# A change to a kernel

A Trainium2 kernel in raw Bass. Each change is traced through the code before it is run; then its result is given, and at the end why.

## The inputs

The reference program's inputs, by name, type and shape:

~~~text
L0_attn_x: float32 [1, 8192, 512]
L0_attn_W_qkv: float32 [512, 1536]
L0_attn_b_qkv: float32 [1536]
L0_attn_W_out: float32 [512, 512]
L0_attn_b_out: float32 [512]
L0_ffn_w_gate: int32 [1536, 512]
L0_ffn_w_up: int32 [1536, 512]
L0_ffn_w_down: int32 [512, 1536]
L0_c: float32 [1, 512]
L0_wmod: float32 [512, 3072]
~~~

## The kernel

This version passes the check below. Parts that the changes do not touch are left out, as marked.

~~~python
from collections import namedtuple
from contextlib import ExitStack
import numpy as np
import concourse.bass as bass
from concourse import mybir
F32 = mybir.dt.float32
F32R = mybir.dt.float32r
I32 = mybir.dt.int32
ALU = mybir.AluOpType
ACT = mybir.ActivationFunctionType
AX = mybir.AxisListType
P = 128
# ... lines 13 to 18 left out
HPC = P // E
GT = 4
GN = GT * P
# ... lines 22 to 28 left out
Q_SCALE = float(E) ** -0.5
EXACT = 1024.0
SA, CA, SB, CB = range(4)
# ... lines 32 to 36 left out
Signals = namedtuple("Signals", "wide_ready wd_in xt_ps xf_ready a_ready y_gated y_ready y_out xr_ready state_ready ktok_ready op_ready pj_ready part_out b_ready sum_made b_high")
Shared = namedtuple("Shared", "xg xf h_hi h_lo ring b_hi b_lo full wd silu_sum saved gate h y x_res gb_row pairs sums dn")
# ... lines 39 to 51 left out
def build(nc, x, w_qkv, b_qkv, b_cols, w_out, b_out, c_vec, c_row, w_mod, w_mod_t, ffn_words, out):
    top = ExitStack()
    with top:
        def sem(name):
            return top.enter_context(nc.semaphore(name))
# ... lines 57 to 65 left out
        mod_col = sbuf(top, "mod_col", [P, 4, C])
# ... lines 67 to 78 left out
        xt_hi, xt_lo = [None, None], [None, None]
        kt, qt, v, r_den = [None, None], [None, None], [None, None], [None, None]
        for i in range(2):
            xt_hi[i] = sbuf(top, f"xt_hi{i}", [P, C, GN], F32R)
# ... lines 83 to 114 left out
        attn, att, shared = attention(nc, top, sem, sbuf, psum, ident, gb_dram, mod_col, half_neg, w_hi, w_lo, xt_hi, xt_lo,
# ... lines 116 to 118 left out
        ffn = feed_forward(sem, later, ident, mod_col, half_neg, norm, gb_dram, parts, att, shared, x_mid, out)
# ... lines 120 to 149 left out
def attention(nc, s, sem, sbuf, psum, ident, gb_dram, mod_col, half_neg, w_hi, w_lo, xt_hi, xt_lo, ga_row,
# ... lines 151 to 157 left out
    xf = sbuf(s, "xf", [P, 2, GN])
# ... lines 159 to 169 left out
    sc = psum(s, "sc", [P, HPC, 512])
    num = psum(s, "num", [P, 512])
    state = psum(s, "state", [P, 512])
    y_bank, turn_bank, den_bank, x_bank = (sc[:, i, :] for i in range(HPC))
# ... lines 174 to 177 left out
    const_done, pool_chain, c_ready, mod_ready, bias_ready = (
        sem("const_done"), sem("pool_chain"), sem("c_ready"), sem("mod_ready"), sem("bias_ready"))
    col_ready, ga_copied, ga_chain, ga_ready = (sem("col_ready"), sem("ga_copied"), sem("ga_chain"), sem("ga_ready"))
# ... lines 181 to 183 left out
    xt_ps, xf_ready, xt_hi_done, xt_lo_done = sem("xt_ps"), sem("xf_ready"), sem("xt_hi_done"), sem("xt_lo_done")
# ... lines 185 to 206 left out
    b_lo = [[(xt_hi[0], xt_lo[0], xt_hi[1], xt_lo[1])[i // C][:, i % C, :] for i in (2 * op, 2 * op + 1)] for op in range(7)]
# ... lines 208 to 217 left out
    shared = Shared([xg[:, t, :] for t in range(GT)] + [z[:, i, :] for z in (z_exp, z_relu) for i in range(2)],
                    [xf[:, 0, :], xf[:, 1, :], r_den[0][:, 0, :], r_den[0][:, 1, :]],
# ... lines 220 to 224 left out
                    [sc[:, 2, :], sc[:, 3, :]], [pj[:, 0, :], pj[:, 1, :]],
                    [num[:, :], sc[:, 0, :], sc[:, 1, :], state[:, :]])
    raw_qk = [buf[:, :, :].rearrange("p c n -> p (c n)").rearrange("p (k n) -> p k n", k=2) for buf in (kt[1], qt[1])]
    raw_v, raw_o = v[1], r_den[1]
    wt_sa, wt_ca, wt_sb, wt_cb = kt[0], qt[0], v[0], r_den[0]
    wm_late = (kt[1], qt[1])
    late_bank = tuple(sc[:, i, :] for i in range(2))
# ... lines 232 to 240 left out
    def sync(sp, first_loads):
        def load_group(g):
            wait(sp, xt_ps, C * g)
# ... lines 244 to 288 left out
        load_turned(2, SB_MOD, wt_sb)
        load_turned(3, CB_MOD, wt_cb)
# ... lines 291 to 298 left out
        def group(g, parity):
# ... lines 300 to 303 left out
            else:
# ... lines 305 to 307 left out
                sp.wait_ge(xt_ps, C * (NG + half))
# ... lines 309 to 334 left out
    def gpsimd(pool, low):
# ... lines 336 to 338 left out
        def q_times_sum(g, parity, c):
# ... lines 340 to 342 left out
            pool.tensor_tensor(out=prod[:, :], in0=k_sum[:, c % 2, :], in1=qt[parity][:, c, :],
                               op=ALU.mult).then_inc(prod_ready, 1)
# ... lines 345 to 352 left out
        def add_bias(tile, slot, uses):
            wait(pool, xr_in[slot], 16 * (uses + 1))
            pool.tensor_tensor(out=x_res[:, slot, :], in0=x_res[:, slot, :], in1=gabo_row[:, :],
                               op=ALU.add).then_inc(xr_ready, 1)
        def residual(tile, slot):
            wait(pool, xr_ready, tile + 1)
            wait(pool, y_gated, tile + 1)
            pool.tensor_tensor(out=x_res[:, slot, :], in0=y[:, :], in1=x_res[:, slot, :],
                               op=ALU.add).then_inc(y_ready, 1)
        def make_parts(g, parity, k):
# ... lines 363 to 365 left out
            pool.tensor_tensor(out=a22, in0=a21, in1=a22, op=ALU.add).then_inc(unit_made, 1)
# ... lines 367 to 407 left out
        pool.wait_ge(col_ready, 2)
        pool.tensor_scalar(ga_sign[:, :], ga_row[:, :], 0.0, 2.0, ALU.is_ge, ALU.mult).then_inc(ga_chain, 1)
        pool.wait_ge(ga_chain, 1)
        pool.tensor_scalar(ga_sign[:, :], ga_sign[:, :], -1.0, None, ALU.add).then_inc(ga_chain, 1)
        pool.wait_ge(ga_chain, 2)
        pool.tensor_tensor(out=ga_row[:, :], in0=ga_row[:, :], in1=ga_sign[:, :], op=ALU.mult).then_inc(ga_chain, 1)
# ... lines 414 to 416 left out
        pool.tensor_tensor(out=ga_row[:, :], in0=ga_row[:, :], in1=ga_sign[:, :], op=ALU.mult).then_inc(ga_ready, 1)
        pool.wait_ge(ga_ready, 1)
        pool.wait_ge(bo_in, 16)
        pool.tensor_tensor(out=gabo_row[:, :], in0=gabo_row[:, :], in1=ga_row[:, :], op=ALU.mult).then_inc(ga_ready, 1)
# ... lines 421 to 457 left out
                q_times_sum(n, other, 3)
            last_bias(g, 3)
            if not isinstance(g, int):
                make_parts(g, parity, 1)
            if ahead:
                prod_low(n, 3)
            last_residual(g, 3)
            a_low(g * GT + 3)
        groups(pool, 2, NG - 2, group)
        add_bias(NG * GT - 1, 1, NG * 2 - 1)
        def last_tile():
            residual(NG * GT - 1, 1)
        return last_tile
    def scalar(act, high):
        def evacuate(g, i, bank):
            c, to = i, (x_full[T1] + x_full[T4])[i]
            if g > NG:
                c, to = (0, 2, 1, 3)[i], (xf[:, 0, :], x_full[B22][0], xf[:, 1, :], x_full[B22][1])[i]
            act.wait_ge(pj_ready, (g - 1) * UNITS)
            act.wait_ge(xt_ps, g * C + i + 1)
            act.wait_ge(xt_lo_done, NG * C)
            act.activation(to, bank, ACT.Identity, bias=mod_col[:, SB, c:c + 1],
                           scale=mod_col[:, CB, c:c + 1]).then_inc(xf_ready, 1)
        def xt_full(g, c, bank):
            if isinstance(g, int) and g == NG:
                return evacuate(g, c, bank)
            wait(act, xt_ps, g * C + c + 1)
            wait(act, xt_lo_done, g * C + c - 1)
            act.activation(xf[:, c % 2, :], bank, ACT.Identity, bias=mod_col[:, SA, c:c + 1],
                           scale=mod_col[:, CA, c:c + 1]).then_inc(xf_ready, 1)
        def xt_high(g, parity, c):
            if isinstance(g, int) and g == NG:
                return
            wait(act, xf_ready, g * C + c + 1)
            act.activation(xt_hi[parity][:, c, :], xf[:, c % 2, :], ACT.Copy).then_inc(xt_hi_done, 1)
        def exp_relu(g, n):
            kind, c = unit_of(n)
            bias, scale = qk_bias[:, 1 - kind, c:c + 1], (1.0, Q_SCALE)[kind]
            wait(act, pj_ready, g * UNITS + n + 1)
            wait(act, phi_ready, g * 2 * C + n - 1)
            act.activation(z_exp[:, n % 2, :], pj[:, n % 2, :], ACT.Relu, bias=qk_neg[:, 1 - kind, c:c + 1],
                           scale=-scale).then_inc(below_ready, 1)
            act.activation(z_relu[:, n % 2, :], pj[:, n % 2, :], ACT.Relu, bias=bias, scale=scale).then_inc(relu_ready, 1)
            wait(act, below_ready, g * 2 * C + n + 1)
            act.activation(z_exp[:, n % 2, :], z_exp[:, n % 2, :], ACT.Exp, scale=-1.0).then_inc(exp_ready, 1)
        def prod_high(g, c):
            wait(act, prod_ready, g * C + c + 1)
            wait(act, den_ps, g * C + c)
            act.activation(prod_hi[:, :], prod[:, :], ACT.Copy).then_inc(prod_hi_ready, 1)
        def den_out(g, parity, c, bank):
            wait(act, den_ps, g * C + c + 1)
            act.activation(r_den[parity][:, c, :], bank, ACT.Copy, bias=EPS_DEN).then_inc(den_ready, 1)
        def k_rows(tile):
            wait(act, kt_ps, tile + 1)
            wait(act, state_ready, tile)
            act.activation(k_tok[:, :], turn_bank_of(tile), ACT.Copy).then_inc(ktok_ready, 1)
        def state_out(tile):
            wait(act, state_ready, tile + 1)
            act.activation(kv_diag[:, :, :].rearrange("p c f -> p (c f)"), state[:, :], ACT.Copy).then_inc(kv_ready, 1)
        def a_high(tile):
            wait(act, a_ready, tile + 1)
            wait(act, op_ready, tile)
            act.activation(a_hi[:, :], a_t[:, :], ACT.Copy).then_inc(a_hi_ready, 1)
        def unit_to_float(g, parity, k):
            wait(act, most_ready, g * 3 + (2 * k - 4))
            buf = r_den[1 - parity][:, 2 + k, :]
            act.activation(buf, buf.bitcast(I32), ACT.Copy).then_inc(unit_float[k], 1)
        def down_to_float(g, parity):
            wait(act, most_ready, g * 3 + (-3))
            buf = r_den[1 - parity][:, 1, :]
            act.activation(buf, buf.bitcast(I32), ACT.Copy).then_inc(down_float, 1)
        def high_part(raw_w, i, at, hi_done, k):
            act.wait_ge(w_in[i], 16)
            act.activation(w_hi[:, k, at:at + D], raw_w[:, k, :], ACT.Copy).then_inc(hi_done, 1)
        act.dma_start(xg[:, :, :], x_groups[0, :, :, :]).then_inc(x_in, 16)
        act.wait_ge(c_in, 32)
        act.activation(silu_row[:, :], silu_row[:, :], ACT.Silu).then_inc(c_ready, 1)
        act.activation(c_col[:, :], c_col[:, :], ACT.Silu).then_inc(c_ready, 1)
        for k in range(C):
            act.wait_ge(w_in[k // 2], 16)
# ... lines 538 to 545 stand in the diff
        exp_relu(0, 0)
        exp_relu(0, 1)
        exp_relu(0, 2)
        prod_high(0, 0)
        exp_relu(0, 3)
        high_part(raw_o, 3, WO, o_hi, 0)
        exp_relu(0, 4)
        high_part(raw_o, 3, WO, o_hi, 1)
        exp_relu(0, 5)
        high_part(raw_o, 3, WO, o_hi, 2)
        act.wait_ge(col_ready, 2)
        den_out(0, 0, 0, num[:, :])
        prod_high(0, 1)
        exp_relu(0, 6)
        high_part(raw_o, 3, WO, o_hi, 3)
        act.wait_ge(late_mm, 1)
        act.activation(ga_row[:, :], late_bank[0], ACT.Copy).then_inc(ga_copied, 1)
        exp_relu(0, 7)
        den_out(0, 0, 1, num[:, :])
        prod_high(0, 2)
        act.wait_ge(late_mm, 2)
        act.activation(gb_row[:, :], late_bank[1], ACT.Copy).then_inc(gb_ready, 1)
        for c in range(2):
            xt_full(1, c, sc[:, c + 2, :])
            xt_high(1, 1, c)
        den_out(0, 0, 2, num[:, :])
        prod_high(0, 3)
        for c in range(2, C):
            xt_full(1, c, sc[:, c - 2, :])
            xt_high(1, 1, c)
        den_out(0, 0, 3, num[:, :])
        def group(g, parity):
            ahead = not isinstance(g, int) or g + 1 < NG
            two_ahead = not isinstance(g, int) or g + 2 <= NG
            n = g + 1
            other = 1 - parity
            last = isinstance(g, int) and g == NG - 1
            if ahead:
                exp_relu(n, 0)
                exp_relu(n, 1)
            k_rows(g * GT)
            a_high(g * GT)
            if ahead:
                exp_relu(n, 2)
            state_out(g * GT)
            if last:
                for op in (B11, B21):
                    for k in range(2):
                        high(0, op, k)
            if ahead:
                prod_high(n, 0)
                exp_relu(n, 3)
                exp_relu(n, 4)
                den_out(n, other, 0, den_bank)
            k_rows(g * GT + 1)
            if ahead:
                prod_high(n, 1)
            a_high(g * GT + 1)
            if not isinstance(g, int):
                unit_to_float(g, parity, 0)
                down_to_float(g, parity)
            if ahead:
                exp_relu(n, 5)
            state_out(g * GT + 1)
            if ahead:
                exp_relu(n, 6)
                exp_relu(n, 7)
                if not isinstance(g, int):
                    act.wait_ge(down_out, g * 16 + (-16))
                den_out(n, other, 1, den_bank)
                prod_high(n, 2)
            if two_ahead:
                xt_full(g + 2, 0, x_bank)
                xt_high(g + 2, parity, 0)
            k_rows(g * GT + 2)
            if last:
                evacuate(NG + 1, 0, sc[:, 3, :])
                evacuate(NG + 1, 1, sc[:, 1, :])
            a_high(g * GT + 2)
            if two_ahead:
                xt_full(g + 2, 1, x_bank)
                xt_high(g + 2, parity, 1)
# ... lines 628 to 635 left out
            if two_ahead:
                xt_full(g + 2, 2, x_bank)
                xt_high(g + 2, parity, 2)
            if not last:
                k_rows(g * GT + 3)
            if last:
                for op in (B22, T1, T2, T4):
                    high(0, op, 0)
                evacuate(NG + 1, 2, sc[:, 3, :])
            a_high(g * GT + 3)
            if last:
                evacuate(NG + 1, 3, sc[:, 1, :])
# ... lines 648 to 653 left out
            if two_ahead:
                xt_full(g + 2, 3, x_bank)
                xt_high(g + 2, parity, 3)
# ... lines 657 to 659 left out
    def vector(dve, sum_of, low):
# ... lines 661 to 665 left out
        def norm_var(g):
            wait(dve, ln_chain, 2 * g + 1)
            wait(dve, xn_ready, g)
            if not isinstance(g, int):
                dve.sem_inc(dve_passed, 1)
# ... lines 671 to 674 left out
            dve.tensor_scalar(var_eps[:, 0:GT], mean_var[:, 0:GT, 1], EPS_LN, None, ALU.add).then_inc(var_ready, 1)
        def norm_x(g):
            wait(dve, rstd_ready, g + 1)
            for t in range(GT):
                ins = dve.tensor_scalar(xg[:, t, :], xg[:, t, :], mean_var[:, t, 0:1], rstd[:, t:t + 1],
                                        ALU.subtract, ALU.mult)
            ins.then_inc(xn_ready, 1)
        def xt_low(g, parity, c):
            if isinstance(g, int) and g == NG:
                return
            wait(dve, xt_hi_done, g * C + c + 1)
            dve.tensor_tensor(out=xt_lo[parity][:, c, :], in0=xf[:, c % 2, :],
                              in1=xt_hi[parity][:, c, :].bitcast(F32), op=ALU.subtract).then_inc(xt_lo_done, 1)
        def feature(g, parity, n):
            kind, c = unit_of(n)
            to = (kt, qt)[kind][parity]
            wait(dve, exp_ready, g * 2 * C + n + 1)
            dve.scalar_tensor_tensor(to[:, c, :], z_relu[:, n % 2, :], EPS_FEAT, z_exp[:, n % 2, :],
                                     ALU.add, ALU.add).then_inc(phi_ready, 1)
            if kind == 0:
                wait(dve, phi_ready, g * 2 * C + n + 1)
                wait(dve, prod_ready, g * C + c - 1)
                first = isinstance(g, int) and g == 0
                wait(dve, past_ready, (g - 1) * C + c + 1)
                dve.tensor_tensor_scan(k_sum[:, c % 2, :], to[:, c, :], to[:, c, :],
                                       0.0 if first else k_past[:, c:c + 1],
                                       ALU.add, ALU.bypass).then_inc(ksum_ready, 1)
                wait(dve, ksum_ready, g * C + c + 1)
                dve.tensor_copy(k_past[:, c:c + 1], k_sum[:, c % 2, GN - 1:GN]).then_inc(past_ready, 1)
        def v_rows(g, parity, t):
            wait(dve, pj_ready, g * UNITS + 2 * C + t + 1)
            dve.tensor_tensor(out=v[parity][:, t, :], in0=pj[:, t % 2, :], in1=bv_row[:, :],
                              op=ALU.add).then_inc(v_ready, 1)
        def recip(g, parity, c):
            wait(dve, den_ready, g * C + c + 1)
            dve.reciprocal(r_den[parity][:, c, :], r_den[parity][:, c, :]).then_inc(rden_ready, 1)
        def mask(tile):
            wait(dve, sc_ready, tile + 1)
            for h in range(HPC):
                dve.tensor_tensor(out=probs[:, h, :].rearrange("p (c i) -> p c i", c=C),
                                  in0=sc[:, h, :].rearrange("p (c i) -> p c i", c=C),
                                  in1=causal[:, :].rearrange("p (a i) -> p a i", a=1).broadcast_to([P, C, P]),
                                  op=ALU.mult).then_inc(probs_ready, 1)
        def divide(tile, g, parity, t):
            wait(dve, num_ready, tile + 1)
            wait(dve, rden_ready, (g + 1) * C)
            wait(dve, a_lo_ready, tile)
            dve.tensor_tensor(out=a_t[:, :].rearrange("p (c i) -> p c i", c=C),
                              in0=num[:, :].rearrange("p (c i) -> p c i", c=C),
                              in1=r_den[parity][:, :, t * P:(t + 1) * P], op=ALU.mult).then_inc(a_ready, 1)
        def gate_y(tile):
            wait(dve, op_ready, tile + 1)
            if isinstance(tile, int) and tile == 0:
                dve.wait_ge(ga_ready, 2)
            wait(dve, y_ready, tile)
            dve.tensor_tensor(out=y[:, :], in0=y_bank_of(tile), in1=ga_row[:, :],
                              op=ALU.mult).then_inc(y_gated, 1)
        def gate_last(g, t):
            tile = g * GT + t - 1
            if not isinstance(tile, int) or tile >= 0:
                gate_y(tile)
        def word_size(i, slot, words, landed):
            wait(dve, *landed)
            dve.tensor_reduce(most[:, slot:slot + 1], words.bitcast(I32), AX.X, ALU.max,
                              apply_absolute_value=True).then_inc(most_ready, 1)
            wait(dve, most_ready, i + 2)
            wait(dve, most_merged, i + 1)
            dve.tensor_tensor(out=most_of_all[:, :], in0=most_of_all[:, :], in1=most[:, slot:slot + 1],
                              op=ALU.max).then_inc(most_merged, 1)
        chain = [0]
        def link(ins):
            chain[0] += 1
            ins.then_inc(late_chain, 1)
            dve.wait_ge(late_chain, chain[0])
        def modulation_column(i, wt, row):
            dve.wait_ge(wt_in[i], 16)
            for c in range(C):
                ins = dve.tensor_tensor_reduce(junk[:, :], wt[:, c, :], silu_row[:, :], 1.0, 0.0, ALU.mult, ALU.add,
                                               mod_col[:, row, c:c + 1])
                link(ins)
        dve.memset(half_neg[:, :], -0.5)
        link(dve.memset(head_diag[:, :], 0.0))
        for h in range(HPC):
            ins = dve.memset(head_diag[h * E:(h + 1) * E, h * E:(h + 1) * E], 1.0)
        link(ins)
        dve.tensor_copy(head_ones[:, :], head_diag[:, :])
        dve.memset(ones[:, :], 1.0)
        dve.memset(most[:, :], 0.0).then_inc(most_ready, 1)
        dve.memset(most_of_all[:, :], 0.0).then_inc(most_merged, 1)
        dve.memset(kv_diag[:, :, :], 0.0).then_inc(init_done, 1)
        norm_stats(0)
        norm_var(0)
        dve.wait_ge(c_ready, 1)
        modulation_column(0, wt_sa, SA)
        norm_x(0)
        modulation_column(1, wt_ca, CA)
        dve.tensor_scalar(mod_col[:, CA, :], mod_col[:, CA, :], 1.0, None, ALU.add).then_inc(mod_ready, 1)
        dve.wait_ge(qkb_in, 16)
        link(dve.tensor_scalar(qk_bias[:, 0, :], qk_bias[:, 0, :], Q_SCALE, None, ALU.mult))
        dve.tensor_scalar(qk_neg[:, :, :], qk_bias[:, :, :], -1.0, None, ALU.mult).then_inc(bias_ready, 1)
        dve.wait_ge(const_done, 2)
        dve.wait_ge(c_ready, 2)
        for k in range(C):
            ins = dve.tensor_scalar(c_bc[:, k, :], causal[:, :], 0.0, c_col[:, k:k + 1], ALU.mult, ALU.add)
        ins.then_inc(c_bc_ready, 1)
        for k in range(C):
# ... lines 781 to 794 stand in the diff
        feature(0, 0, 4)
# ... lines 796 to 814 stand in the diff
            two_ahead = not isinstance(g, int) or g + 2 <= NG
            n = g + 1
            other = 1 - parity
            last = isinstance(g, int) and g == NG - 1
            checked = isinstance(g, int) and g == NG - 2
            if checked:
                dve.wait_ge(most_merged, 3 * HB + 1)
                dve.tensor_scalar(beyond[:, :], most_of_all[:, :], EXACT, None, ALU.is_gt).then_inc(beyond_ready, 1)
            if not isinstance(g, int) or g > 0:
                v_rows(g, parity, 3)
            mask(g * GT)
            recip(g, parity, 3)
            if ahead:
                feature(n, other, 0)
            gate_last(g, 0)
            divide(g * GT, g, parity, 0)
            if checked:
                dve.wait_ge(beyond_ps, 1)
                dve.tensor_scalar(wide[:, :], x_bank[0:1, 0:1], 0.5, None, ALU.is_gt).then_inc(wide_ready, 1)
            if ahead:
                feature(n, other, 1)
            if two_ahead or last:
                norm_stats(g + 2)
                norm_var(g + 2)
            mask(g * GT + 1)
            if ahead:
                feature(n, other, 2)
                feature(n, other, 3)
            gate_last(g, 1)
            if not isinstance(g, int):
                word_size(g * 3 + (-6), 0, r_den[other][:, 2, :], (unit_in[0], g * 16 + (-16)))
                word_size(g * 3 + (-5), 1, r_den[other][:, 1, :], (down_in, g * 16 + (-16)))
            divide(g * GT + 1, g, parity, 1)
            if two_ahead or last:
                norm_x(g + 2)
            if ahead:
                feature(n, other, 4)
            mask(g * GT + 2)
            if ahead:
                feature(n, other, 5)
                recip(n, other, 0)
                feature(n, other, 6)
            gate_last(g, 2)
            divide(g * GT + 2, g, parity, 2)
            if two_ahead:
                xt_low(g + 2, parity, 0)
            if not isinstance(g, int):
                word_size(g * 3 + (-4), 2, r_den[other][:, 3, :], (unit_in[1], g * 16 + (-16)))
            if ahead:
                feature(n, other, 7)
            if two_ahead:
                xt_low(g + 2, parity, 1)
            if last:
                for op in (T1, T2, T3, T4):
                    sum_of(0, op, 0)
            if ahead:
                v_rows(n, other, 0)
            mask(g * GT + 3)
            if ahead:
                recip(n, other, 1)
                v_rows(n, other, 1)
            gate_last(g, 3)
            divide(g * GT + 3, g, parity, 3)
            if two_ahead:
                xt_low(g + 2, parity, 2)
            if ahead:
                v_rows(n, other, 2)
            if two_ahead:
                xt_low(g + 2, parity, 3)
            if ahead:
                recip(n, other, 2)
            if last:
                for op in (T1, T2, B22):
                    low(0, op, 0)
                for op in (T1, T2, T3, T4):
                    sum_of(0, op, 1)
                for op in (T1, T2, B22):
                    low(0, op, 1)
        groups(dve, 2, NG - 2, group)
        def last_tile():
            gate_y(NG * GT - 1)
        return last_tile
    def tensor(pe):
        def x_turn(g, c, bank):
            wait(pe, xn_ready, g + 1)
            wait(pe, xf_ready, g * C + c - (C if isinstance(g, int) and g < 2 else 0))
            for t in range(GT):
                mm = pe.transpose(bank[:, t * P:(t + 1) * P], xg[:, t, c * P:(c + 1) * P], ident[:, :])
            mm.then_inc(xt_ps, 1)
        def turn_second(i, bank):
# ... lines 905 to 908 left out
            mm.then_inc(xt_ps, 1)
        def project(g, parity, u):
# ... lines 911 to 922 left out
            for i, (hi_w, hi_x, k) in enumerate(passes):
                w = w_hi if hi_w else w_lo
                xt = (xt_hi if hi_x else xt_lo)[parity]
                if first and hi_w and hi_x:
                    pe.wait_ge(qk_hi, k + 1)
                    pe.wait_ge(xt_hi_done, k + 1)
# ... lines 929 to 945 left out
        def scores(tile, g, parity, t):
# ... lines 947 to 954 left out
            if not isinstance(g, int) or g + 2 <= NG:
                wait(pe, xf_ready, (g + 2) * C + (0, 0, 0, 2)[t])
            else:
                wait(pe, xf_ready, (NG + 1) * C + (0, 0, 0, 2)[t])
            cols = slice(t * P, (t + 1) * P)
            for c in range(C):
                for h in range(HPC):
                    rows = slice(h * E, (h + 1) * E)
                    mm = pe.matmul(sc[:, h, c * P:(c + 1) * P], kt[parity][rows, c, cols], qt[parity][rows, c, cols],
# ... lines 964 to 1007 left out
        def gate_products(i):
            pe.wait_ge(wm_late_in[i], 16)
            pe.wait_ge(xf_ready, C)
# ... lines 1011 to 1016 left out
        for c in range(C):
            x_turn(0, c, sc[:, c, :])
        for u in range(UNITS):
# ... lines 1020 to 1030 left out
            if u == 8:
                x_turn(1, 0, sc[:, 2, :])
                x_turn(1, 1, sc[:, 3, :])
            if u == 10:
                pe.wait_ge(ga_copied, 1)
                x_turn(1, 2, sc[:, 0, :])
                pe.wait_ge(gb_ready, 1)
                x_turn(1, 3, sc[:, 1, :])
# ... lines 1039 to 1045 left out
        def rest(g, parity, t):
# ... lines 1047 to 1069 left out
            if not ahead and t >= 2:
                pe.wait_ge(probs_ready, (tile + 1) * HPC)
                turn_second(2 * t - 4, sc[:, 3, :])
            numerators(tile, g, parity, t)
            if not ahead and t >= 2:
                turn_second(2 * t - 3, sc[:, 1, :])
# ... lines 1076 to 1111 left out
    signals = Signals(wide_ready, wd_in, xt_ps, xf_ready, a_ready, y_gated, y_ready, y_out, xr_ready, state_ready, ktok_ready, op_ready,
                      pj_ready, part_out + made_out, b_ready, sum_made, b_high)
    return Programs(sync, gpsimd, scalar, vector, tensor), signals, shared
def feed_forward(sem, later, ident, mod_col, half_neg, norm, gb_dram, parts, att, shared, x_mid, out):
    stats, mean_var, var_eps, rstd = norm[1:5]
    xg, xf, h_hi, h_lo, (blocks, filled), b_hi, b_lo, full, wd, total, saved, gate, h, y, x_res, gb_row, xs, sums, dn = shared
# ... lines 1118 to 1124 left out
    xt_ps, xf_ready = sem("fxt_ps"), sem("fxf_ready")
# ... lines 1126 to 1142 left out
    def operand(G, op, k):
        if isinstance(G, int) and G == 0:
            return full[{B11: T1, B21: T4}.get(op, op)][k]
        return {B11: xf[0], B21: xf[2], B22: xf[3]}.get(op, full[op][k]) if k == 0 else full[op][k]
    def wait_turned(eng, G, k, which):
        if isinstance(G, int) and G == 0:
            eng.wait_ge(att.xf_ready, (NG + 1) * C + (0, 0, 2 * k + 1, 2 * k + 2)[which])
        else:
            wait(eng, xf_ready, G * 8 + (4 * k + which - 7))
# ... lines 1152 to 1161 left out
    def sync(sp):
# ... lines 1163 to 1167 left out
        def load_x(G):
            if isinstance(G, int) and G == 1:
                sp.wait_ge(att.xt_ps, (NG + 2) * C)
            else:
                wait(sp, xt_ps, (G - 1) * 8)
# ... lines 1173 to 1216 left out
    def gpsimd(pool):
# ... lines 1218 to 1228 left out
        def residual(G, i):
            wait(pool, y_gated, G * 16 + (i + 1))
            wait(pool, xr_in[i % 4], G * 64 + 16 * (i // 4 + 1))
            pool.tensor_tensor(out=x_res[i % 4], in0=y[i % 2], in1=x_res[i % 4], op=ALU.add).then_inc(y_ready, 1)
# ... lines 1233 to 1257 left out
    def scalar(act):
# ... lines 1259 to 1267 left out
        def evacuate(G, i, bank):
            k, which = divmod(i, 4)
            c = (k, k + 2, k, k + 2)[which]
            wait(act, xt_ps, G * 8 + (i - 7))
# ... lines 1272 to 1278 left out
            to = xf[(0, 2, 1, 3)[which]] if k == 0 else (full[B11][1], full[B21][1], xf[1], full[B22][1])[which]
            act.activation(to, bank, ACT.Identity, bias=mod_col[:, SB, c:c + 1],
                           scale=mod_col[:, CB, c:c + 1]).then_inc(xf_ready, 1)
# ... lines 1282 to 1293 left out
        def silu1(G, q):
            wait(act, c11_ready, G * HB + (q + 1))
            wait(act, h1_ready, G * HB + q)
            act.activation(gate[0], c11, ACT.Silu, scale=W_SCALE).then_inc(g1_ready, 1)
        def silu2(G, q):
# ... lines 1299 to 1302 left out
            act.activation(gate[1], c12, ACT.Silu, scale=W_SCALE).then_inc(g2_ready, 1)
# ... lines 1304 to 1361 left out
    def vector(dve):
        def sum_of(G, op, k):
            a, b, c, d = xf if k == 0 else (full[B11][1], xf[1], full[B21][1], full[B22][1])
            if isinstance(G, int) and G == 0:
                a, b, c, d = full[T1][k], xf[k], full[T4][k], full[B22][k]
# ... lines 1367 to 1383 left out
        def norm_var(G):
            wait(dve, ln_chain, G * 5 + (-1))
            if not isinstance(G, int):
                dve.sem_inc(dve_passed, 1)
# ... lines 1388 to 1391 left out
            dve.tensor_scalar(var_eps[:, :], mean_var[:, :, 1], EPS_LN, None, ALU.add).then_inc(var_ready, 1)
        def norm_x(G, pair):
            wait(dve, rstd_ready, G)
            for t in (2 * pair, 2 * pair + 1):
                ins = dve.tensor_scalar(xg[t], xg[t], mean_var[:, t, 0:1], rstd[:, t:t + 1], ALU.subtract, ALU.mult)
            ins.then_inc(xn_ready, 1)
        def add_c11(G, q):
# ... lines 1399 to 1401 left out
            dve.tensor_tensor(out=c11, in0=sums[0], in1=s12, op=ALU.add).then_inc(c11_ready, 1)
        def add_c12(G, q):
# ... lines 1404 to 1406 left out
            dve.tensor_tensor(out=c12, in0=sums[1], in1=s12, op=ALU.add).then_inc(c12_ready, 1)
        def add_c22(G, q):
            wait(dve, p7_ps, G * HB + (q + 1))
            wait(dve, s5_ready, G * HB + (q + 1))
            dve.tensor_tensor(out=c22, in0=xs[q % 2], in1=s5, op=ALU.add).then_inc(c22_ready, 1)
        def times_gate1(G, q):
# ... lines 1413 to 1415 left out
            dve.tensor_tensor(out=h[0], in0=xs[q % 2], in1=gate[0], op=ALU.mult).then_inc(h1_ready, 1)
        def times_gate2(G, q):
# ... lines 1418 to 1420 left out
            dve.tensor_tensor(out=h[1], in0=c22, in1=gate[1], op=ALU.mult).then_inc(h2_ready, 1)
        def gate_y(G, i):
# ... lines 1423 to 1426 left out
            dve.tensor_tensor(out=y[i % 2], in0=dn[i % 4], in1=gb_row[:, :], op=ALU.mult).then_inc(y_gated, 1)
        sign, size = xf[2], xf[3]
        def clamp_sizes():
            dve.wait_ge(gb_in, 16)
            dve.tensor_scalar(sign, gb_row[:, :], 0.0, 2.0, ALU.is_ge, ALU.mult)
            dve.scalar_tensor_tensor(size, gb_row[:, :], -1.0, gb_row[:, :], ALU.mult, ALU.max).then_inc(gb_chain, 1)
        def clamp_signs():
# ... lines 1434 to 1436 left out
            dve.scalar_tensor_tensor(gb_row[:, :], sign, -1.0, size, ALU.add, ALU.mult).then_inc(gb_chain, 1)
        def clamp_scales():
            dve.wait_ge(gb_chain, 3)
            dve.tensor_scalar(gb_row[:, :], gb_row[:, :], W_SCALE, W_SCALE, ALU.mult, ALU.mult).then_inc(gb_done, 1)
# ... lines 1441 to 1514 left out
    def tensor(pe, exact, last_projection):
# ... lines 1516 to 1528 left out
        def p1(G, q):
            wait(pe, ring_in[q % 4], G * 48 + 16 * (q // 4 + 1))
            wait(pe, h1_ready, G * HB + (q - 1))
            if isinstance(G, int) and G == 0 and q == 1:
                pe.wait_ge(att.xf_ready, (NG + 2) * C)
# ... lines 1534 to 1556 left out
        def down(G, i, blocks_of):
            half, t = divmod(i, FT)
            if blocks_of[0] == 0:
                wait(pe, y_gated, G * 16 + (i - 3))
                if isinstance(G, int) and G == 0 and i < 4:
                    pe.wait_ge(att.y_gated, NG * GT)
                    pe.wait_ge(att.xf_ready, (NG + 2) * C)
# ... lines 1564 to 1574 left out
        def turn(G, i, bank):
# ... lines 1576 to 1580 left out
            mm.then_inc(xt_ps, 1)
# ... lines 1582 to 1589 left out
        def body(G):
# ... lines 1591 to 1593 left out
            for half in range(2):
# ... lines 1595 to 1604 left out
                if half and ahead:
                    wait(pe, xf_ready, G * 8 + 1)
                down(G, i, range(4))
                p7(G, first + 5)
                if half and ahead:
                    wait(pe, xf_ready, G * 8 + 2)
                down(G, i + 1, range(4))
                p4(G, first + 5)
                if half and ahead:
# ... lines 1614 to 1619 left out
                    wait(pe, xf_ready, G * 8 + 4)
# ... lines 1621 to 1679 left out
~~~

## The check

Each version is built for the chip and then run in the instruction-level simulator with its race detector on. The run must end, and the outputs must be finite and agree with the reference within bounds. A version can fail by a data race, a semaphore race, a deadlock, NaN or inf, wrong values, a read of memory that it has not written, or a refusal by the build. The simulator fills memory that was never written with NaN and refuses most reads of bytes that still belong to an earlier tile. The race detector takes semaphore waits and drains, with what follows from them, as order. Queue order serves between TensorE's matmuls and transposes, except in the row-tile case below; on another engine it does not order a compute instruction's write after an earlier compute instruction's read, whatever the distance. It also counts as data races, when nothing orders them, two engines on one PSUM bank and 32-partition quadrant, reads included; two matmuls from different row tiles of one tiling mode into one bank and quadrant; and two Pool instructions in which different Q7 cores both read or both write the same 16 partitions, the cores being counted from each operand's start partition. A wait on an engine's compute instruction covers its earlier compute instructions. Most reads of SBUF or PSUM bytes last written under another tensor's name are refused, padding included.

## Change 1, to the kernel above

~~~diff
--- before.py
+++ after.py
@@ -538,8 +538,9 @@
             act.activation(w_hi[:, k, 0:2 * D], raw_qk[k // 2][:, k % 2, :], ACT.Copy).then_inc(qk_hi, 1)
         act.wait_ge(mod_ready, 1)
         for c in range(C):
-            xt_full(0, c, sc[:, c, :])
-            xt_high(0, 0, c)
+            act.wait_ge(xt_ps, c + 1)
+            act.activation(xt_hi[0][:, c, :], sc[:, c, :], ACT.Identity, bias=mod_col[:, SA, c:c + 1],
+                           scale=mod_col[:, CA, c:c + 1]).then_inc(xt_hi_done, 1)
         for k in range(C):
             high_part(raw_v, 2, WV, v_hi, k)
         act.wait_ge(bias_ready, 1)
@@ -781,14 +782,19 @@
             dve.wait_ge(qk_hi, k + 1)
             dve.tensor_tensor(out=w_lo[:, k, 0:2 * D], in0=raw_qk[k // 2][:, k % 2, :],
                               in1=w_hi[:, k, 0:2 * D].bitcast(F32), op=ALU.subtract).then_inc(qk_lo, 1)
+            dve.wait_ge(mod_ready, 1)
+            dve.wait_ge(xt_ps, k + 1)
+            dve.tensor_scalar(xf[:, k % 2, :], sc[:, k, :], mod_col[:, CA, k:k + 1], mod_col[:, SA, k:k + 1],
+                              ALU.mult, ALU.add).then_inc(xf_ready, 1)
+            dve.wait_ge(xf_ready, k + 1)
             xt_low(0, 0, k)
+        modulation_column(2, wt_sb, SB)
+        dve.sem_inc(col_ready, 1)
+        modulation_column(3, wt_cb, CB)
+        dve.tensor_scalar(mod_col[:, CB, :], mod_col[:, CB, :], 1.0, None, ALU.add).then_inc(col_ready, 1)
         feature(0, 0, 0)
         feature(0, 0, 1)
-        modulation_column(2, wt_sb, SB)
-        dve.sem_inc(col_ready, 1)
         feature(0, 0, 2)
-        modulation_column(3, wt_cb, CB)
-        dve.tensor_scalar(mod_col[:, CB, :], mod_col[:, CB, :], 1.0, None, ALU.add).then_inc(col_ready, 1)
         feature(0, 0, 3)
         norm_stats(1)
         norm_var(1)
@@ -796,19 +802,19 @@
         feature(0, 0, 5)
         norm_x(1)
         feature(0, 0, 6)
-        recip(0, 0, 0)
-        feature(0, 0, 7)
         dve.wait_ge(bv_in, 16)
         v_rows(0, 0, 0)
-        recip(0, 0, 1)
+        feature(0, 0, 7)
         v_rows(0, 0, 1)
+        recip(0, 0, 0)
         xt_low(1, 1, 0)
         xt_low(1, 1, 1)
         v_rows(0, 0, 2)
-        recip(0, 0, 2)
+        recip(0, 0, 1)
         v_rows(0, 0, 3)
         xt_low(1, 1, 2)
         xt_low(1, 1, 3)
+        recip(0, 0, 2)
         dve.wait_ge(gb_saved, 16)
         def group(g, parity):
             ahead = not isinstance(g, int) or g + 1 < NG
~~~

### Trace

1. The diff, hunk by hunk.
 - scalar, 538: `xt_full(0, c)` and `xt_high(0, 0, c)` give way to one Identity activation from `sc[:, c, :]` to `xt_hi[0][:, c, :]`. It waits on `mod_ready` and `xt_ps` and increments `xt_hi_done`.
 - vector, 781: each k gains a wait on `mod_ready` and `xt_ps`, a `tensor_scalar` from `sc[:, k, :]` to `xf[:, k % 2, :]` with `xf_ready`, and a wait on `xf_ready`. Modulation columns 2 and 3 move ahead of `feature(0, 0, 0)`.
 - vector, 796: `recip`, `feature(0, 0, 7)` and `v_rows` change places.

2. Waits removed on scalar. `xt_full(0, c)` waited for `xt_ps` c + 1 and `xt_lo_done` c - 1. `xt_high` waited for `xf_ready` c + 1. Only the `xt_ps` wait is kept. ACT no longer writes `xf` for group 0, so the `xt_lo_done` wait has nothing of `xf` to protect there. `xt_hi[0][:, c, :]` is a fresh slice for each c.

3. Is each new operand legal? PSUM input with SBUF `[P, 1]` scale and bias suits both engines, and each instruction has one PSUM tensor input. `mod_col[:, CA]` and `mod_col[:, SA]` are complete before `mod_ready` 1: the chain links wait out the columns, and the +1.0 instruction carries the increment. Both compute x * CA + SA, so the high and low parts agree apart from rounding.

4. Is the write of `xf` after an earlier read ordered on DVE? At k = 2, `tensor_scalar` writes `xf[:, 0, :]`, which `xt_low(0, 0, 0)` read. At k = 1 the queue had waited for `xf_ready` 2, carried by an instruction issued after `xt_low(0, 0, 0)`, and that wait covers earlier ones. At k = 3, `dve.wait_ge(xf_ready, k + 1)` with value 3 covers `xt_low(0, 0, 1)` likewise. The read of `xf` in `xt_low` follows the wait for k + 1, so the write is visible.

5. Are the two readers of `sc` ordered? Take k = c = 0. PE finishes `x_turn(0, 0, sc[:, 0, :])` and `xt_ps` is 1. ACT has passed `mod_ready` 1 and `xt_ps` 1, and reads bank `sc[:, 0, :]` on 128 partitions. DVE passes `qk_hi` 1, `mod_ready` 1 and `xt_ps` 1, and reads the same bank.
 - DVE after ACT would need `xt_hi_done` 1 before the `tensor_scalar`. That wait sits in `xt_low`, behind it.
 - ACT after DVE would need `xf_ready` 1, whose wait went with `xt_high`.
 - `qk_hi` comes from ACT instructions before its `mod_ready` wait, so it says nothing about the activation.
 Neither direction is closed.

6. The middle and last trips. At k = 2, DVE has seen `xt_hi_done` 2, which covers ACT's reads of banks 0 and 1 but not bank 2. ACT's c = 2 waits only for `xt_ps` 3. At k = 3, DVE has seen `xt_hi_done` 3 and ACT's read of bank 3 is free of it. All four trips show an unordered pair in one bank and all four quadrants. The Trainium skill's PSUM page says two engines on one bank and quadrant collide even when both only read, and the check counts this as a data race.

7. Could a hang come first? `x_turn(0, c)` waits `xf_ready` at most c - 4, so not at all. DVE k = 3 needs `xt_ps` 4 and `qk_hi` 4, both produced without group 0 features. Columns 2 and 3 need `wt_in[2]` and `wt_in[3]`; the loads' own waits are left out. `v_rows(0, 0, 0)` before `feature(0, 0, 7)` needs `pj_ready` 9; the printed ACT order reaches `exp_relu(0, 7)` with no need of that feature. PE lines 1020 to 1030 are left out. No cycle shows.

8. Is `xf_ready`, now incremented by two engines, a semaphore race? ACT's first increment is in `xt_full(1, 0)`, long after `exp_relu(0, 0)`, which needs `pj_ready` 1. Projection over `xt_lo` needs the group's last `xt_lo_done`, issued after `xf_ready` 4; the exact wait stands in left-out lines. ACT itself also waits `xt_lo_done` 3 there.

9. Reuse of banks: `gate_products` waits `xf_ready` 4. By then DVE had passed `xt_hi_done` 3, so ACT's reads of `sc` 0 and 1, the late banks, are over.

10. Weighing: the pair of step 5 is unordered by semaphores on every schedule, very early, before any reordered `recip` or `v_rows` matters. Both engines wait for the same `mod_ready` and `xt_ps`, so overlap is also likely in time. Steps 7 and 8 leave only unseen lines. The expected first failure is a PSUM bank conflict between ACT and DVE on `sc[:, k, :]`.

Verdict before the run: it fails with a data race (chance of passing: 4 in 100).

### Result

The version failed with a data race.

~~~text
PsumBankConflict: PSUM bank conflict (core 0): DVE READ(sc) and the earlier Activation READ(sc) both use PSUM bank 2, partitions 0-31, and nothing orders them: the earlier instruction is Activation instruction #8 and engine DVE is only synchronized with Activation instructions through #4.
Prior Instruction I-1832 : ACT Activation wait:S[xt_ps]>=1 out=[dt.float32r@xt_hi0_set:[[2048, 128], [1, 512]]] in=[dt.float32@sc_set:[[2048, 128], [1, 512]], dt.float32@mod_col_set:[[16, 128], [1, 1]], dt.float32@mod_col_set+4:[[16, 128], [1, 1]], 0] func=ActivationFunctionType.Identity  update:S[xt_hi_done]++1
Current Instruction I-3831 : DVE TensorScalarPtr wait:S[xt_ps]>=1 out=[dt.float32@xf_set:[[1024, 128], [1, 512]]] in=[dt.float32@sc_set:[[2048, 128], [1, 512]], dt.float32@mod_col_set+4:[[16, 128], [1, 1]], dt.float32@mod_col_set:[[16, 128], [1, 1]]] op0=AluOpType.mult reverse0=False op1=AluOpType.add reverse1=False apply_transpose=False is_tensor_scalar_addr=False is_scalar_tensor_tensor=False is_tensor_tensor_scan=False negate_second_output=False  update:S[xf_ready]++1
~~~

## Trying a fix

Step 5 found it: I-1832 and I-3831 are the k = 0 reads of `sc[:, 0, :]`; both carry only `xt_ps` >= 1. DVE knows ACT through #4, the activation is #8. The repair moves DVE's `xt_hi_done` k + 1 wait ahead of each `tensor_scalar`, closing all four trips.

~~~diff
--- before.py
+++ after.py
@@ -785,4 +785,5 @@
             dve.wait_ge(mod_ready, 1)
             dve.wait_ge(xt_ps, k + 1)
+            dve.wait_ge(xt_hi_done, k + 1)
             dve.tensor_scalar(xf[:, k % 2, :], sc[:, k, :], mod_col[:, CA, k:k + 1], mod_col[:, SA, k:k + 1],
                               ALU.mult, ALU.add).then_inc(xf_ready, 1)
~~~

Each DVE read of `sc[:, k, :]` now follows ACT's read of that bank. ACT's four activations need no `xf_ready` or `xt_lo_done`, so no cycle arises, and no count changes. `xf_ready` 4 then also covers ACT's bank reads for `gate_products`. The remaining risk is a second fault in the moved columns, `recip` and `v_rows`, whose partners on PE and the loads are partly left out; the printed orders show none. Chance of passing: 87 in 100.

The patched version passed the check.

The run confirms the forecast for the check; the patched version was not run on a chip. The patch cures the fault and gives up the overlap of the two reads of one bank. The cause says it "moves" the wait, but it adds one: the wait in `xt_low` stays, and the `xt_ps` wait is now redundant. A wait for `xf_ready` c + 1 before ACT's activation would order the pair the other way.

## Why change 1 failed

The deciding rule is stated by the check: two engines on one PSUM bank and 32-partition quadrant count as a race when nothing orders them, reads included. Before the change, ACT alone read the bank in `xt_full`, and DVE read `xf`, not the bank.

The results on a chip could be wrong too. The Trainium skill's PSUM page measured ScalarE and VectorE reads overlapping on one bank and quadrant: a collision error and mostly wrong reader data. How often these two reads would overlap was not measured.

The trace in hindsight. The verdict was right. Steps 5 and 6 decided it.

One slip is in step 4: "At k = 3, `dve.wait_ge(xf_ready, k + 1)` with value 3". The value at k = 3 is 4, and that wait follows the write. The wait for 3 stands in trip k = 2, and it is what orders the k = 3 write of `xf[:, 1, :]` after `xt_low(0, 0, 1)`.

Step 10 infers a likely overlap in time from the shared waits, and they do not support that. DVE itself signals `mod_ready` and then has the bias, `c_bc` and first `w_lo` instructions ahead of its first read of `sc`, while ACT may read at once. The missing order is enough for the verdict.

Steps 7 and 8 rested partly on left-out lines, namely the loads and the projection waits. The patched version keeps the new order and the two incrementers of `xf_ready`, so those doubts are settled for the check.

To carry over. When a change gives a PSUM bank a second reading engine, look for an order from one reader's completion to the other's read, by a semaphore or a chain of them. A shared wait on the producer does not order them, and two unordered reads of one bank and quadrant by different engines conflict.
